# A change to a kernel

A Trainium2 kernel in raw Bass. Each change is traced through the code before it is run; then its result is given, and at the end why.

## The inputs

From the reference program:

~~~python
kernel_name = 'mk_prb_d1_jaxref_r4_0e6463'
~~~

The reference program's inputs, by name, type and shape:

~~~text
L0_attn_x: float32 [4, 2048, 256]
L0_attn_Wq: float32 [256, 256]
L0_attn_Wk: float32 [256, 256]
L0_attn_Wv: float32 [256, 256]
L0_attn_Wo: float32 [256, 256]
L0_ffn_w_gate: float32 [704, 256]
L0_ffn_w_up: float32 [704, 256]
L0_ffn_w_down: float32 [256, 704]
~~~

## The kernel

This version passes the check below. Parts that the changes do not touch are left out, as marked.

~~~python
from contextlib import ExitStack
import numpy as np
import concourse.bass as bass
from concourse import mybir
from concourse.bass import ds
ALU = mybir.AluOpType
ACT = mybir.ActivationFunctionType
F32 = mybir.dt.float32
I32 = mybir.dt.int32
BF16 = mybir.dt.bfloat16
AX = mybir.AxisListType
P = 128
BATCH, SEQ, DIM, HEADS, INNER = 4, 2048, 256, 16, 704
HEAD = DIM // HEADS
KT = DIM // P
GROUP = 512
GT = GROUP // P
TILES = BATCH * SEQ // P
GROUPS = BATCH * SEQ // GROUP
HG = 4
HGS = HEADS // HG
GU = 2 * INNER
IT = -(-INNER // P)
FP4_BLOCK = 16
FP4_DOWN = 1.0 - 2.0 ** -21
LN_EPS = 1e-5
MASK = -3.0e38
PARTS = 3
TERMS_Q = (0, 1, 2, 0, 1, 0)
TERMS_K = (0, 0, 0, 1, 1, 2)
TERMS = len(TERMS_Q)
ROWS = TERMS * HEAD
ROWS_M = ROWS + PARTS
VW = 2 * HEAD
QB = SEQ // GROUP
KB = SEQ // P
ITERS = HGS * BATCH
OUTW = HG * HEAD
OT = GT * OUTW
class Chain:
    def __init__(self, eng, sem):
        self.eng, self.sem, self.base, self.n = eng, sem, 0, 0
    def enter(self, base):
        self.base, self.n = base, 0
# ... lines 45 to 48 left out
def await_on(sp, passed, sem, value):
    sp.wait_ge(sem, value)
    sp.sem_inc(passed, 1)
def fp4(nc, link, src, out, amax, scale, inv, scaled, magic):
    shape = [src.shape[0], src.shape[1] // FP4_BLOCK, FP4_BLOCK]
    def blocks(ap):
        return ap.rearrange("p (n b) -> p n b", b=FP4_BLOCK)
    def spread(ap):
        return ap.unsqueeze(2).broadcast_to(shape)
    link(nc.vector.tensor_reduce(amax, blocks(src), AX.X, ALU.max, apply_absolute_value=True))
# ... lines 59 to 68 left out
def norm_ffn_qkv(nc, d, x_all, woT, identf):
    with ExitStack() as ctx:
        def sb(name, shape, dtype=F32):
            return ctx.enter_context(nc.sbuf_tensor(name, shape, dtype))
        def sem(name):
            return ctx.enter_context(nc.semaphore(name))
        gu = ctx.enter_context(nc.psum_tensor("gu", [P, 2, 3 * 512], F32))
        misc = ctx.enter_context(nc.psum_tensor("misc", [P, 2, 512], F32))
# ... lines 77 to 93 left out
        scale = sb("scale", [P, 64])
# ... lines 95 to 134 left out
        sp_passed = sem("sp_passed1")
# ... lines 136 to 141 left out
        BANK_JOBS = len(job_no) // 2
        assert len(job_no) % 2 == 0
        w_jobs = [("gu", k, r) for k in range(KT) for r in (0, 4, 8)] + [("down", i, 0) for i in (0, 2, 4, 5)]
        def wait_full(eng, g, job):
            n = job_no[job]
            eng.wait_ge(bank_full[n % 2], g * BANK_JOBS + n // 2 + 1)
        def wait_taken(eng, g, job):
            n = job_no[job]
            eng.wait_ge(bank_free[n % 2], g * BANK_JOBS + n // 2 + 2)
        @block.sync
        def _(sp):
            sp.dma_start(wgu_raw, d["w_gu"].rearrange("(r p) k -> p r k", p=P)).then_inc(w_loaded, 16)
            sp.dma_start(wd_raw[:], d["w_down"].rearrange("(r p) k -> p r k", p=P)).then_inc(w_loaded, 16)
            sp.dma_start(identf[:], d["identf"]).then_inc(w_loaded, 16)
            sp.dma_start(wqkvT[:], d["wqkvT"].rearrange("(t p) n -> p t n", p=P)).then_inc(w_loaded, 16)
            sp.dma_start(woT[:], d["woT"].rearrange("(t p) n -> p t n", p=P)).then_inc(w_loaded, 16)
            xr = d["x"].rearrange("(t p) k -> p t k", p=P)
            for g in range(GROUPS):
                sp.dma_start(x_all[:, g * GT:(g + 1) * GT, :], xr[:, g * GT:(g + 1) * GT, :]).then_inc(x_loaded, 16)
            with sp.Fori(0, GROUPS) as g:
                await_on(sp, sp_passed, rope_ready, g + 1)
                sp.dma_start(cs[:, 0, :], d["cos"][:, ds(g * GROUP, GROUP)]).then_inc(cs_loaded, 16)
                sp.dma_start(cs[:, 1, :], d["sin"][:, ds(g * GROUP, GROUP)]).then_inc(cs_loaded, 16)
                for p, (ready, start) in enumerate(((part1_ready, 0), (part2_ready, 0), (part3_ready, 1))):
                    await_on(sp, sp_passed, ready, g + 1 + start)
                    for half in range(2):
                        for f in range(4):
                            dst = d["qkp"][p, f // 2, 2 * (f % 2) + half, ds(g, 1)].rearrange("a r c -> (a r) c")
                            sp.dma_start(dst, parts[64 * half:64 * half + 64, p, f, :]).then_inc(parts_stored, 16)
                for t in (GT - 2, GT - 1):
                    wait_taken(sp, g, ("v", t))
                    sp.sem_inc(sp_passed, 1)
                sp.dma_start(d["vscr"][:, ds(g, 1)].rearrange("h g p c -> p (h g) c"),
                             vt[:].rearrange("p h t a b -> p h (t a b)")).then_inc(v_stored, 16)
            await_on(sp, sp_passed, parts_stored, GROUPS * PARTS * 8 * 16 + 1)
            await_on(sp, sp_passed, v_stored, GROUPS * 16 + 1)
# ... lines 178 to 245 left out
        def _(act):
            for n, (kind, a, r0) in enumerate(w_jobs):
                act.wait_ge(w_turned, n + 1)
                if kind == "gu":
                    w = min(4, GU // P - r0) * P
                    nc.scalar.copy(wguT[:, a, r0 * P:r0 * P + w], misc[:, n % 2, 0:w]).then_inc(w_taken[n % 2], 1)
                elif a < 4:
                    nc.scalar.copy(wdT[:, a:a + 2, :], misc[:, n % 2, :].rearrange("p (a b) -> p a b", a=2)
                                   ).then_inc(w_taken[n % 2], 1)
                else:
                    w = min(P, INNER - a * P)
                    nc.scalar.copy(wdT[0:w, a, :], misc[0:w, n % 2, 0:DIM]).then_inc(w_taken[n % 2], 1)
            act.wait_ge(var_ready, 1)
            nc.scalar.activation(std[:], var[:], ACT.Sqrt).then_inc(std_ready, 1)
            def norm(g, t):
                nc.scalar.activation(xn[:, t, :], x_all[:, ds(g * GT + t, 1), :].rearrange("p a b -> p (a b)"),
                                     ACT.Identity, scale=rstd[:, ds(g * GT + t, 1)],
                                     bias=nmr[:, ds(g * GT + t, 1)]).then_inc(xn_ready, 1)
            act.wait_ge(ln_ready, 1)
            for t in range(GT):
                norm(0, t)
            def group(g, more):
                for kind, t in kinds:
                    if kind == "down":
                        continue
                    if kind == "gu":
                        act.wait_ge(gu_full, g * GT + t + 1)
                        nc.scalar.activation(silu[:, t % 2, :], gu[:, t % 2, 0:INNER], ACT.Silu).then_inc(silu_ready, 1)
                        if t == 1 and more:
                            wait_full(act, g, ("x", GT - 1))
                            for u in range(GT):
                                norm(g + 1, u)
                        continue
                    n = job_no[kind, t]
                    bank = misc[:, n % 2, :]
                    wait_full(act, g, (kind, t))
                    if kind == "x":
                        dst, src = xT[:, :, t * P:(t + 1) * P], bank.rearrange("p (k c) -> p k c", c=P)
                    elif kind == "qk":
                        if t == 0:
                            act.wait_ge(rest_ready, g + 1)
                        dst, src = raw[:, t, :], bank
                    elif kind == "v":
                        if t == 0:
                            act.wait_ge(v_stored, g * 16 + 1)
                        dst = vt[:, :, t, :, 0:HEAD]
                        src = bank[:, 0:DIM].rearrange("p (g h e) -> p g h e", g=HGS, h=HG)
                    elif kind == "h0":
                        dst, src = hT[:, t % 2, 0:4, :], bank.rearrange("p (k c) -> p k c", c=P)
                    else:
                        dst = hT[:, t % 2, 4:IT, :]
                        src = bank[:, 0:(IT - 4) * P].rearrange("p (k c) -> p k c", c=P)
                    nc.scalar.copy(dst, src).then_inc(bank_free[n % 2], 1)
            with act.Fori(0, GROUPS - 1) as g:
                group(g, True)
            group(GROUPS - 1, False)
        @block.gpsimd
        def _(pool):
            nc.gpsimd.memset(vt[:], 1.0).then_inc(pads_set, 1)
            for s, n in ((bank_free[0], 1), (bank_free[1], 1), (gu_free, 2), (rope_ready, 1), (rest_ready, 1),
                         (part3_ready, 1), (parts_stored, 1), (v_stored, 1)):
                pool.sem_inc(s, n)
            wide = [P, 4, GROUP]
            with pool.Fori(0, GROUPS) as g:
                pool.wait_ge(turn_ready, g + 1)
                pool.wait_ge(cs_loaded, g * 32 + 32)
                nc.gpsimd.tensor_tensor(raw[:], raw[:], cs[:, 0, :].unsqueeze(1).broadcast_to(wide),
                                        ALU.mult).then_inc(pool_chain, 1)
                nc.gpsimd.tensor_tensor(turned[:], turned[:], cs[:, 1, :].unsqueeze(1).broadcast_to(wide),
                                        ALU.mult).then_inc(pool_chain, 1)
                pool.wait_ge(pool_chain, g * 2 + 2)
                nc.gpsimd.tensor_tensor(raw[:], raw[:], turned[:], ALU.add).then_inc(rope_ready, 1)
                pool.wait_ge(part1_ready, g + 1)
                nc.gpsimd.tensor_tensor(turned[:], raw[:], parts[:, 0, :, :], ALU.subtract).then_inc(rest_ready, 1)
                pool.wait_ge(part2_ready, g + 1)
                nc.gpsimd.tensor_tensor(parts[:, 2, :, :], turned[:], parts[:, 1, :, :],
                                        ALU.subtract).then_inc(part3_ready, 1)
        @block.vector
        def _(dve):
# ... lines 325 to 371 left out
            def add_down(g, t):
                n = job_no["down", t]
                wait_full(dve, g, ("down", t))
                xt = x_all[:, ds(g * GT + t, 1), :].rearrange("p a b -> p (a b)")
                nc.vector.tensor_tensor(xt, misc[:, n % 2, 0:DIM], xt, ALU.add).then_inc(bank_free[n % 2], 1)
            quantise_x(0)
            first = link.n
            per_group = FP4_LINKS * (GT + 1)
            def group(g, more):
                link.enter(g * per_group + first)
                wait_taken(dve, g, ("qk", 2))
# ... lines 383 to 385 left out
                nc.vector.stream_shuffle(turned[:].rearrange("p a b -> p (a b)"), raw[:].rearrange("p a b -> p (a b)"),
                                         [i ^ (HEAD // 2) for i in range(32)]).then_inc(turn_ready, 1)
                hidden(g, 0)
                hidden(g, 1)
# ... lines 390 to 406 left out
def attention_plan():
    tiles, n = [], 0
    for qb in range(QB):
        for j in range(GT):
            for c in range(qb):
                for h in range(HG):
                    tiles.append(("tile", n, qb, j, c, h, 1, GROUP))
                    n += 1
            heads = (4, 2, 1, 1)[j]
            for h in range(0, HG, heads):
                tiles.append(("tile", n, qb, j, qb, h, heads, (j + 1) * P))
                n += 1
        tiles.append(("top", qb))
    events, rows, since = [], [], 0
    for t in tiles:
        events.append(t)
        if t[0] == "top":
            rows += [("row", t[1], j) for j in range(GT)]
            since = 0
        else:
            since += 1
            if rows and since >= 3:
                events.append(rows.pop(0))
    steps = [(qb, kb, kb - 4 * qb if kb >= 4 * qb else None) for qb in range(QB) for kb in range(4 * qb + 4)]
    weight = [GT if j is None else GT - j for _, _, j in steps]
    total, wait = sum(weight), sum(weight[:4])
    plan, done, at, out = [], 0, 0, []
    for n, (qb, kb, j) in enumerate(steps):
        plan.append(("scores", n, qb, kb, j))
        if n:
            plan.append(("weigh", n - 1, *steps[n - 1]))
        plan += out
        out = [("out", qb - 1)] if kb == 0 and n else []
        done += weight[n]
        upto = len(events) * max(0, done - wait) // (total - wait)
        plan += events[at:upto]
        at = upto
    plan += [("weigh", n, *steps[n])] + rows + [("out", QB - 1)]
    return plan, len(steps), sum(t[0] == "tile" for t in tiles)
def attention(nc, d, identf):
    plan, STEPS, MAX_TILES = attention_plan()
    assert MAX_TILES % 2 == 0
    PAIRS = 2 * STEPS
    ROW_JOBS = QB * GT
    last_step = {e[2]: e[1] for e in plan if e[0] == "scores"}
    first_tile = {}
    for e in plan:
        if e[0] == "tile":
            first_tile.setdefault(e[2], e[1])
    last_tile = {e[2]: e[1] for e in plan if e[0] == "tile"}
    with ExitStack() as ctx:
        def sb(name, shape, dtype=F32):
            return ctx.enter_context(nc.sbuf_tensor(name, shape, dtype))
        def sem(name):
            return ctx.enter_context(nc.semaphore(name))
        score = ctx.enter_context(nc.psum_tensor("score", [P, 4, GROUP], F32))
        acc = ctx.enter_context(nc.psum_tensor("acc", [P, GROUP], F32))
        tile = ctx.enter_context(nc.psum_tensor("tile", [P, 2, GROUP], F32))
        side = ctx.enter_context(nc.psum_tensor("side", [P, GROUP], F32))
        qs = [sb(f"qs{i}", [P, HG, SEQ], BF16) for i in range(2)]
        ks = [sb(f"ks{i}", [P, HG, SEQ], BF16) for i in range(2)]
        vs = [sb(f"vs{i}", [P, QB, GT, HG, VW]) for i in range(2)]
        prob = sb("prob", [P, 4, 2, GROUP])
        top = sb("top", [P, GT, HG, QB])
        topm = sb("topm", [P, GT * HG])
        rest = sb("rest", [P, GT * HG])
        top_parts = sb("top_parts", [P, QB, GT * HG, PARTS], BF16)
        acc_sb = sb("acc_sb", [P, GROUP])
        recip = sb("recip", [P, GT * HG])
        ot = sb("ot", [P, 2, GT * HG, HEAD])
        identb = sb("identb", [P, P], BF16)
        masks_f = sb("masks_f", [P, 2, P])
        masks = sb("masks_b", [P, 2, P], BF16)
        masks_loaded = sem("masks_loaded")
        consts_ready = sem("consts_ready")
        q_loaded = [[sem(f"q_loaded{i}_{c}") for c in range(QB)] for i in range(2)]
        k_loaded = [[sem(f"k_loaded{i}_{c}") for c in range(QB)] for i in range(2)]
        v_loaded = [sem("v_loaded0"), sem("v_loaded1")]
        scores_ready = sem("scores_ready")
        probs_ready = sem("probs_ready")
        pv_done = sem("pv_done")
        acc_taken = sem("acc_taken")
        tile_full = sem("tile_full")
        tile_taken = sem("tile_taken")
        dve_links = sem("dve_links")
        top_ready = sem("top_ready")
        row_full = sem("row_full")
        row_taken = sem("row_taken")
        out_full = sem("out_full")
        out_ready = sem("out_ready")
        out_stored = [sem("out_stored0"), sem("out_stored1")]
        sp_passed = sem("sp_passed2")
        block = ctx.enter_context(nc.Block())
        @block.sync
        def _(sp):
            sp.dma_start(masks_f[:], d["masks"].rearrange("m p c -> p m c")).then_inc(masks_loaded, 16)
            def stack(buf, which, terms, it, c, loaded):
                for n, part in enumerate(terms):
                    src = d["qkp"][part, which].rearrange("h g r c -> (h g) r c")[ds(it * QB + c, 1)]
                    sp.dma_start(buf[n * HEAD:(n + 1) * HEAD, :, c * GROUP:(c + 1) * GROUP],
                                 src.rearrange("a (h e) c -> e (a h) c", e=HEAD)).then_inc(loaded, 16)
            def v_load(par, it):
                src = d["vscr"].rearrange("h g p c -> (h g) p c")[ds(it * QB, QB)]
                sp.dma_start(vs[par][:].rearrange("p g t h e -> p g (t h e)"),
                             src.rearrange("g p c -> p g c")).then_inc(v_loaded[par], 16)
            for it in range(2):
                for c in range(QB):
                    stack(qs[it], 0, TERMS_Q, it, c, q_loaded[it][c])
                    stack(ks[it], 1, TERMS_K, it, c, k_loaded[it][c])
                v_load(it, it)
            def store(it, qb):
                await_on(sp, sp_passed, out_ready, it * QB + qb + 1)
                dst = d["oscr"].rearrange("h g p c -> (h g) p c")[ds(it * QB + qb, 1)]
                sp.dma_start(dst.rearrange("a p c -> (a p) c"),
                             ot[:, qb % 2].rearrange("p t e -> p (t e)")).then_inc(out_stored[qb % 2], 16)
            def iteration(it, par, more):
                for qb in range(QB):
                    if more:
                        await_on(sp, sp_passed, scores_ready, it * PAIRS + 2 * last_step[qb] + 2)
                        stack(qs[par], 0, TERMS_Q, it + 2, qb, q_loaded[par][qb])
                    if qb:
                        store(it, qb - 1)
                if more:
                    for c in range(QB):
                        stack(ks[par], 1, TERMS_K, it + 2, c, k_loaded[par][c])
                    await_on(sp, sp_passed, pv_done, it * STEPS + STEPS + 2)
                    v_load(par, it + 2)
                store(it, QB - 1)
            with sp.Fori(0, ITERS // 2 - 1) as i:
                iteration(i * 2, 0, True)
                iteration(i * 2 + 1, 1, True)
            iteration(ITERS - 2, 0, False)
            iteration(ITERS - 1, 1, False)
            await_on(sp, sp_passed, out_stored[0], ITERS * QB // 2 * 16 + 1)
            await_on(sp, sp_passed, out_stored[1], ITERS * QB // 2 * 16 + 1)
        @block.tensor
        def _(pe):
            pe.wait_ge(consts_ready, 4)
            def max_tile(it, i, par, e):
                _, n, qb, j, c, h0, heads, width = e
                if first_tile[qb] == n:
                    pe.wait_ge(q_loaded[par][qb], i * (TERMS * 16) + TERMS * 16)
                    pe.wait_ge(k_loaded[par][qb], i * (TERMS * 16) + TERMS * 16)
                pe.wait_ge(tile_taken, it * MAX_TILES + n + 1)
                q0, k0 = (GT * qb + j) * P, c * GROUP
                for h in range(heads):
                    mm = nc.tensor.matmul(tile[:, n % 2, h * width:(h + 1) * width],
                                          qs[par][0:ROWS, h0 + h, q0:q0 + P], ks[par][0:ROWS, h0 + h, k0:k0 + width],
                                          start=(h == 0), stop=True, skip_group_check=True)
                if c == qb:
                    for h in range(heads):
                        mm = nc.tensor.matmul(tile[:, n % 2, (h + 1) * width - P:(h + 1) * width], identb[:],
                                              masks[:, 0, :], start=False, stop=True, skip_group_check=True)
                mm.then_inc(tile_full, 1)
            def side_free(it, before):
                if before[0] == "row":
                    pe.wait_ge(row_taken, (it + 1) * ROW_JOBS + GT * before[1] + before[2] + 1)
                else:
                    pe.wait_ge(acc_taken, it * QB + before[1] + 2)
                    pe.wait_ge(out_ready, it * QB + before[1] + 1)
            def max_row(it, qb, j):
                pe.wait_ge(top_ready, it * QB + qb + 1)
                for h in range(HG):
                    mm = nc.tensor.matmul(side[ROWS:ROWS_M, h * P:(h + 1) * P], top_parts[:, qb, j * HG + h, :],
                                          identb[:], start=True, stop=True)
                mm.then_inc(row_full, 1)
            def scores(it, par, e):
                _, n, qb, kb, j = e
                if kb == 0:
                    pe.wait_ge(row_taken, it * ROW_JOBS + GT * (qb + 1))
                off = 0 if j is None else j * P
                width = GROUP - off
                for pair in range(2):
                    k = 2 * n + pair
                    pe.wait_ge(probs_ready, it * PAIRS + k + 1)
                    for u in range(2):
                        h = 2 * pair + u
                        bank = score[:, 2 * (k % 2) + u, :]
                        mm = nc.tensor.matmul(bank[:, 0:width], ks[par][0:ROWS_M, h, kb * P:(kb + 1) * P],
                                              qs[par][0:ROWS_M, h, qb * GROUP + off:(qb + 1) * GROUP],
                                              start=True, stop=True)
                        if j is not None:
                            mm = nc.tensor.matmul(bank[:, 0:P], identb[:], masks[:, 1, :], start=False, stop=True,
                                                  skip_group_check=True)
                    mm.then_inc(scores_ready, 1)
            def weigh(it, i, par, e):
                _, n, qb, kb, j = e
                if n == 0:
                    pe.wait_ge(v_loaded[par], i * 16 + 16)
                if kb == 0:
                    pe.wait_ge(acc_taken, it * QB + qb + 1)
                pe.wait_ge(probs_ready, it * PAIRS + 2 * n + 2 + 2)
                off = 0 if j is None else j * P
                for h in range(HG):
                    mm = nc.tensor.matmul(acc[h * VW:(h + 1) * VW, off:GROUP], vs[par][:, kb // GT, kb % GT, h, :],
                                          prob[:, (2 * n + h // 2) % 4, h % 2, 0:GROUP - off],
                                          start=(kb == 0), stop=True, skip_group_check=True)
                mm.then_inc(pv_done, 1)
            def out_turn(it, qb):
                pe.wait_ge(acc_taken, it * QB + qb + 2)
                for t in range(GT):
                    mm = nc.tensor.transpose(side[:, t * P:(t + 1) * P], acc_sb[:, t * P:(t + 1) * P], identf[:])
                mm.then_inc(out_full, 1)
            before = None
            for e in plan:
# ... lines 612 to 616 left out
                    max_row(0, e[1], e[2])
                    before = e
            def iteration(it, i, par, more):
                before = ("row", -1, GT - 1)
                for e in plan:
                    if e[0] == "scores":
                        scores(it, par, e)
                    elif e[0] == "weigh":
                        weigh(it, i, par, e)
                    elif e[0] == "out":
                        side_free(it, before)
                        out_turn(it, e[1])
                        before = e
                    elif more and e[0] == "tile":
                        max_tile(it + 1, i + par, 1 - par, e)
                    elif more and e[0] == "row":
                        side_free(it, before)
                        max_row(it + 1, e[1], e[2])
                        before = e
                pe.wait_ge(out_ready, it * QB + QB)
            with pe.Fori(0, ITERS // 2 - 1) as i:
                iteration(i * 2, i, 0, True)
                iteration(i * 2 + 1, i, 1, True)
            iteration(ITERS - 2, ITERS // 2 - 1, 0, True)
            iteration(ITERS - 1, ITERS // 2 - 1, 1, False)
        @block.scalar
        def _(act):
            def exponentials(it, e):
                _, n, qb, kb, j = e
                width = GROUP if j is None else GROUP - j * P
                act.wait_ge(pv_done, it * STEPS + n + 1)
                for pair in range(2):
                    k = 2 * n + pair
                    act.wait_ge(scores_ready, it * PAIRS + k + 1)
                    nc.scalar.activation(prob[:, k % 4, :, 0:width], score[:, 2 * (k % 2):2 * (k % 2) + 2, 0:width],
                                         ACT.Exp, scale=HEAD ** -0.5).then_inc(probs_ready, 1)
            def take_acc(it, e):
                act.wait_ge(pv_done, it * STEPS + e[1] + 1 + 2)
                nc.scalar.copy(acc_sb[:], acc[:]).then_inc(acc_taken, 1)
            def take_row(it, par, qb, j):
                act.wait_ge(row_full, it * ROW_JOBS + GT * qb + j + 1)
                q0 = (GT * qb + j) * P
                nc.scalar.copy(qs[par][ROWS:ROWS_M, :, q0:q0 + P],
                               side[ROWS:ROWS_M, :].rearrange("p (h q) -> p h q", h=HG)).then_inc(row_taken, 1)
            for e in plan:
                if e[0] == "row":
                    take_row(0, 0, e[1], e[2])
            def iteration(it, par, more):
                for e in plan:
                    if e[0] == "scores":
                        exponentials(it, e)
                    elif e[0] == "weigh" and e[1] == last_step[e[2]]:
                        take_acc(it, e)
                    elif more and e[0] == "row":
                        take_row(it + 1, 1 - par, e[1], e[2])
            with act.Fori(0, ITERS // 2 - 1) as i:
                iteration(i * 2, 0, True)
                iteration(i * 2 + 1, 1, True)
            iteration(ITERS - 2, 0, True)
            iteration(ITERS - 1, 1, False)
        @block.gpsimd
        def _(pool):
            for s, n in ((probs_ready, 2), (pv_done, 2), (acc_taken, 1), (tile_taken, 2), (out_stored[0], 1),
                         (out_stored[1], 1)):
                pool.sem_inc(s, n)
            for par in range(2):
                nc.gpsimd.memset(ks[par][ROWS:P, :, :], 1.0).then_inc(consts_ready, 1)
        @block.vector
        def _(dve):
            link = Chain(dve, dve_links)
            TOP_LINKS, OUT_LINKS = 4 * QB, QB
            nc.vector.tensor_copy(identb[:], identf[:]).then_inc(consts_ready, 1)
            dve.wait_ge(masks_loaded, 16)
            nc.vector.tensor_copy(masks[:], masks_f[:]).then_inc(consts_ready, 1)
            def reduce_tile(it, e):
                _, n, qb, j, c, h0, heads, width = e
                dve.wait_ge(tile_full, it * MAX_TILES + n + 1)
                nc.vector.tensor_reduce(top[:, j, h0:h0 + heads, c],
                                        tile[:, n % 2, 0:heads * width].rearrange("p (h k) -> p h k", h=heads),
                                        AX.X, ALU.max).then_inc(tile_taken, 1)
            def maxima(it, qb):
                dve.wait_ge(tile_taken, it * MAX_TILES + last_tile[qb] + 1 + 2)
                part = top_parts[:, qb]
                link(nc.vector.tensor_reduce(topm[:], top[:, :, :, 0:qb + 1].rearrange("p j h c -> p (j h) c"),
                                             AX.X, ALU.max, negate=True))
                link(nc.vector.tensor_copy(part[:, :, 0], topm[:]))
                link(nc.vector.tensor_tensor(rest[:], topm[:], part[:, :, 0], ALU.subtract))
                link(nc.vector.tensor_copy(part[:, :, 1], rest[:]))
                nc.vector.tensor_tensor(part[:, :, 2], rest[:], part[:, :, 1], ALU.subtract).then_inc(top_ready, 1)
            def normalise(it, qb):
                dve.wait_ge(out_full, it * QB + qb + 1)
                sums = side[:].rearrange("p (t e) -> p t e", e=VW)
                link(nc.vector.reciprocal(recip[:], sums[:, :, HEAD]))
                dve.wait_ge(out_stored[qb % 2], it * (QB // 2 * 16) + qb // 2 * 16 + 1)
                nc.vector.tensor_tensor(ot[:, qb % 2], sums[:, :, 0:HEAD],
                                        recip[:].unsqueeze(2).broadcast_to([P, GT * HG, HEAD]),
                                        ALU.mult).then_inc(out_ready, 1)
            for e in plan:
                if e[0] == "tile":
                    reduce_tile(0, e)
                elif e[0] == "top":
                    maxima(0, e[1])
            def iteration(it, more):
                link.enter(it * (TOP_LINKS + OUT_LINKS) + TOP_LINKS)
                for e in plan:
                    if e[0] == "out":
                        normalise(it, e[1])
                    elif more and e[0] == "tile":
                        reduce_tile(it + 1, e)
                    elif more and e[0] == "top":
                        maxima(it + 1, e[1])
                assert link.n == OUT_LINKS + TOP_LINKS * more
            with dve.Fori(0, ITERS // 2 - 1) as i:
                iteration(i * 2, True)
                iteration(i * 2 + 1, True)
            iteration(ITERS - 2, True)
            iteration(ITERS - 1, False)
def out_projection(nc, d, x_all, woT, identf, out):
    PAIR = 2 * GT
    with ExitStack() as ctx:
        def sb(name, shape, dtype=F32):
            return ctx.enter_context(nc.sbuf_tensor(name, shape, dtype))
        def sem(name):
            return ctx.enter_context(nc.semaphore(name))
        turned = ctx.enter_context(nc.psum_tensor("o_turned", [P, 2, 512], F32))
        prod = ctx.enter_context(nc.psum_tensor("o_prod", [P, 2, 512], F32))
# ... lines 743 to 751 left out
        sp_passed = sem("sp_passed3")
        block = ctx.enter_context(nc.Block())
        @block.sync
        def _(sp):
            rows = out.rearrange("(g t p) k -> g p t k", t=GT, p=P)
            def load(g, par):
                for h in range(HGS):
                    src = d["oscr"][h, ds(g, 1)].rearrange("a p (t e) -> p (a t) e", e=OUTW)
                    sp.dma_start(att[par][:, :, h * OUTW:(h + 1) * OUTW], src).then_inc(att_loaded[par], 16)
            load(0, 0)
            load(1, 1)
            def pair(i, more):
                for par in range(2):
                    if more:
                        await_on(sp, sp_passed, turn_full, i * PAIR + GT * (par + 1) + 2)
                        load(i * 2 + 2 + par, par)
                    await_on(sp, sp_passed, prod_taken, i * PAIR + GT * (par + 1) + 2)
                    sp.dma_start(rows[ds(i * 2 + par, 1)].rearrange("a p t k -> p (a t) k"), y[par][:]
                                 ).then_inc(y_stored[par], 16)
            with sp.Fori(0, GROUPS // 2 - 1) as i:
                pair(i, True)
            pair(GROUPS // 2 - 1, False)
            await_on(sp, sp_passed, y_stored[0], GROUPS // 2 * 16 + 1)
            await_on(sp, sp_passed, y_stored[1], GROUPS // 2 * 16 + 1)
        @block.tensor
        def _(pe):
            def turn(i, t):
                par = t // GT
                if t % GT == 0:
                    pe.wait_ge(att_loaded[par], i * (16 * HGS) + 16 * HGS)
                pe.wait_ge(turn_taken, i * PAIR + t + 1)
                for k in range(KT):
                    mm = nc.tensor.transpose(turned[:, t % 2, k * P:(k + 1) * P],
                                             att[par][:, t % GT, k * P:(k + 1) * P], identf[:])
                mm.then_inc(turn_full, 1)
            def project(i, t):
                pe.wait_ge(turn_taken, i * PAIR + t + 1 + 2)
                pe.wait_ge(prod_taken, i * PAIR + t + 1)
                for k in range(KT):
                    mm = nc.tensor.matmul(prod[:, t % 2, 0:DIM], attT[:, t % 2, k * P:(k + 1) * P], woT[:, k, :],
                                          start=(k == 0), stop=(k == KT - 1))
                mm.then_inc(prod_full, 1)
            with pe.Fori(0, GROUPS // 2) as i:
                for t in range(PAIR):
                    turn(i, t)
                    if t:
                        project(i, t - 1)
                project(i, PAIR - 1)
        @block.scalar
        def _(act):
            with act.Fori(0, GROUPS // 2) as i:
                for t in range(PAIR):
                    act.wait_ge(turn_full, i * PAIR + t + 1 + 2)
                    act.wait_ge(prod_full, i * PAIR + t + 1)
                    nc.scalar.copy(attT[:, t % 2, :], turned[:, t % 2, 0:DIM]).then_inc(turn_taken, 1)
        @block.gpsimd
        def _(pool):
            for s, n in ((turn_full, 2), (turn_taken, 2), (prod_full, 2), (prod_taken, 2), (y_stored[0], 1),
                         (y_stored[1], 1)):
                pool.sem_inc(s, n)
        @block.vector
        def _(dve):
            with dve.Fori(0, GROUPS // 2) as i:
                for t in range(PAIR):
                    par = t // GT
                    if t % GT == 0:
                        dve.wait_ge(y_stored[par], i * 16 + 1)
                    dve.wait_ge(prod_full, i * PAIR + t + 1 + 2)
                    nc.vector.tensor_tensor(y[par][:, t % GT, :], prod[:, t % 2, 0:DIM],
                                            x_all[:, ds(i * PAIR + t, 1), :].rearrange("p a b -> p (a b)"),
                                            ALU.add).then_inc(prod_taken, 1)
def program(nc, d, out):
    d["qkp"] = nc.dram_tensor("qkp", [PARTS, 2, HGS, GROUPS, OUTW, GROUP], BF16).ap()
    d["vscr"] = nc.dram_tensor("vscr", [HGS, GROUPS, P, GT * HG * VW], F32).ap()
    d["oscr"] = nc.dram_tensor("oscr", [HGS, GROUPS, P, OT], F32).ap()
    with nc.sbuf_tensor("x_all", [P, TILES, DIM], F32) as x_all, nc.sbuf_tensor("woT_sb", [P, KT, DIM], F32) as woT, \
            nc.sbuf_tensor("identf_sb", [P, P], F32) as identf:
# ... lines 829 to 831 left out
def constants():
# ... lines 833 to 836 left out
    cos = np.cos(angle).astype(np.float32).T[dim % half]
    sin = np.sin(angle).astype(np.float32).T[dim % half] * np.where(dim < half, -1, 1).astype(np.float32)[:, None]
    row, col = np.indices((P, P))
    masks = np.stack([np.where(col <= row, 0.0, MASK), np.where(col >= row, 0.0, MASK)]).astype(np.float32)
    return {"cos": np.tile(cos, (1, BATCH)), "sin": np.tile(sin, (1, BATCH)).astype(np.float32), "masks": masks,
            "identf": np.eye(P, dtype=np.float32)}
def kernel(L0_attn_x, L0_attn_Wq, L0_attn_Wk, L0_attn_Wv, L0_attn_Wo, L0_ffn_w_gate, L0_ffn_w_up, L0_ffn_w_down):
    from concourse import bacc
    from concourse.bass_utils import run_bass_kernel_spmd
    a = {
        "x": np.asarray(L0_attn_x).reshape(BATCH * SEQ, DIM),
        "wqkvT": np.concatenate([np.asarray(w).T for w in (L0_attn_Wq, L0_attn_Wk, L0_attn_Wv)], axis=1),
        "woT": np.asarray(L0_attn_Wo).T,
        "w_gu": np.concatenate([np.asarray(L0_ffn_w_gate), np.asarray(L0_ffn_w_up)], axis=0),
        "w_down": np.asarray(L0_ffn_w_down),
    }
    a.update(constants())
    a = {k: np.ascontiguousarray(v) for k, v in a.items()}
    nc = bacc.Bacc("TRN2", target_bir_lowering=False, num_devices=1)
    d = {k: nc.dram_tensor(f"in_{k}", v.shape, mybir.dt.from_np(v.dtype), kind="ExternalInput").ap()
         for k, v in a.items()}
    out = nc.dram_tensor("out", (BATCH * SEQ, DIM), F32, kind="ExternalOutput").ap()
    program(nc, d, out)
    r = run_bass_kernel_spmd(nc, [{f"in_{k}": v for k, v in a.items()}], core_ids=[0])
    return r.results[0]["out"].reshape(BATCH, SEQ, DIM)
~~~

## The check

Each version is built for the chip and then run in the instruction-level simulator with its race detector on. The run must end, and the outputs must be finite and agree with the reference within bounds. A version can fail by a data race, a semaphore race, a deadlock, NaN or inf, wrong values, a read of memory that it has not written, or a refusal by the build. The simulator fills memory that was never written with NaN and refuses most reads of bytes that still belong to an earlier tile.

## Change 1, to the kernel above

~~~diff
--- before.py
+++ after.py
@@ -420,35 +420,50 @@
     events, rows, since = [], [], 0
     for t in tiles:
         events.append(t)
+        since += 1
         if t[0] == "top":
             rows += [("row", t[1], j) for j in range(GT)]
             since = 0
-        else:
-            since += 1
-            if rows and since >= 3:
-                events.append(rows.pop(0))
+        elif rows and since >= 3:
+            events.append(rows.pop(0))
+    def cost(e):
+        return e[6] * e[7] + 64 if e[0] == "tile" else 0
     steps = [(qb, kb, kb - 4 * qb if kb >= 4 * qb else None) for qb in range(QB) for kb in range(4 * qb + 4)]
     weight = [GT if j is None else GT - j for _, _, j in steps]
-    total, wait = sum(weight), sum(weight[:4])
-    plan, done, at, out = [], 0, 0, []
+    total, done = sum(weight), 0
+    events_total = sum(cost(e) for e in events)
+    plan, at, spent, due = [], 0, 0, {}
     for n, (qb, kb, j) in enumerate(steps):
-        plan.append(("scores", n, qb, kb, j))
+        units = [[("scores", HG * n + h, n, qb, kb, j)] for h in range(HG)]
         if n:
-            plan.append(("weigh", n - 1, *steps[n - 1]))
-        plan += out
-        out = [("out", qb - 1)] if kb == 0 and n else []
+            units.append([("weigh", n - 1, *steps[n - 1])])
+        if kb == 0 and n:
+            due[n + 1] = ("out", qb - 1)
+        if n in due:
+            units[-1].append(due[n])
+        for u, unit in enumerate(units):
+            plan += unit
+            upto = events_total * (done + weight[n] * (u + 1) / len(units)) / total
+            while at < len(events) and spent + cost(events[at]) / 2 <= upto:
+                spent += cost(events[at])
+                plan.append(events[at])
+                at += 1
         done += weight[n]
-        upto = len(events) * max(0, done - wait) // (total - wait)
-        plan += events[at:upto]
-        at = upto
-    plan += [("weigh", n, *steps[n])] + rows + [("out", QB - 1)]
+    plan += [("weigh", n, *steps[n])] + events[at:] + rows + [("out", QB - 1)]
     return plan, len(steps), sum(t[0] == "tile" for t in tiles)
+def slot_free(it, n, per_iteration, slots):
+    if n >= slots:
+        return it * per_iteration + n + 1
+    last = max(m for m in range(per_iteration - slots, per_iteration) if m % slots == n)
+    return it * per_iteration + last - per_iteration + 1 + slots
 def attention(nc, d, identf):
     plan, STEPS, MAX_TILES = attention_plan()
     assert MAX_TILES % 2 == 0
-    PAIRS = 2 * STEPS
+    HEAD_STEPS = HG * STEPS
+    DIAG_HEADS = QB * GT * HG
+    SCORE_SLOTS, TILE_SLOTS, PROB_SLOTS = 3, 3, 2 * HG
     ROW_JOBS = QB * GT
-    last_step = {e[2]: e[1] for e in plan if e[0] == "scores"}
+    last_step = {e[2]: e[1] for e in plan if e[0] == "weigh"}
     first_tile = {}
     for e in plan:
         if e[0] == "tile":
@@ -459,14 +474,14 @@
             return ctx.enter_context(nc.sbuf_tensor(name, shape, dtype))
         def sem(name):
             return ctx.enter_context(nc.semaphore(name))
-        score = ctx.enter_context(nc.psum_tensor("score", [P, 4, GROUP], F32))
+        score = ctx.enter_context(nc.psum_tensor("score", [P, SCORE_SLOTS, GROUP], F32))
         acc = ctx.enter_context(nc.psum_tensor("acc", [P, GROUP], F32))
-        tile = ctx.enter_context(nc.psum_tensor("tile", [P, 2, GROUP], F32))
+        tile = ctx.enter_context(nc.psum_tensor("tile", [P, TILE_SLOTS, GROUP], F32))
         side = ctx.enter_context(nc.psum_tensor("side", [P, GROUP], F32))
         qs = [sb(f"qs{i}", [P, HG, SEQ], BF16) for i in range(2)]
         ks = [sb(f"ks{i}", [P, HG, SEQ], BF16) for i in range(2)]
         vs = [sb(f"vs{i}", [P, QB, GT, HG, VW]) for i in range(2)]
-        prob = sb("prob", [P, 4, 2, GROUP])
+        prob = sb("prob", [P, PROB_SLOTS, GROUP])
         top = sb("top", [P, GT, HG, QB])
         topm = sb("topm", [P, GT * HG])
         rest = sb("rest", [P, GT * HG])
@@ -475,19 +490,21 @@
         recip = sb("recip", [P, GT * HG])
         ot = sb("ot", [P, 2, GT * HG, HEAD])
         identb = sb("identb", [P, P], BF16)
-        masks_f = sb("masks_f", [P, 2, P])
-        masks = sb("masks_b", [P, 2, P], BF16)
-        masks_loaded = sem("masks_loaded")
+        mask = sb("mask", [P, GROUP])
+        mask_loaded = sem("mask_loaded")
         consts_ready = sem("consts_ready")
         q_loaded = [[sem(f"q_loaded{i}_{c}") for c in range(QB)] for i in range(2)]
         k_loaded = [[sem(f"k_loaded{i}_{c}") for c in range(QB)] for i in range(2)]
         v_loaded = [sem("v_loaded0"), sem("v_loaded1")]
         scores_ready = sem("scores_ready")
         probs_ready = sem("probs_ready")
+        mask_done = sem("mask_done")
         pv_done = sem("pv_done")
         acc_taken = sem("acc_taken")
         tile_full = sem("tile_full")
         tile_taken = sem("tile_taken")
+        dve_passed = sem("dve_passed")
+        pool_passed = sem("pool_passed")
         dve_links = sem("dve_links")
         top_ready = sem("top_ready")
         row_full = sem("row_full")
@@ -499,7 +516,7 @@
         block = ctx.enter_context(nc.Block())
         @block.sync
         def _(sp):
-            sp.dma_start(masks_f[:], d["masks"].rearrange("m p c -> p m c")).then_inc(masks_loaded, 16)
+            sp.dma_start(mask[:], d["mask"]).then_inc(mask_loaded, 16)
             def stack(buf, which, terms, it, c, loaded):
                 for n, part in enumerate(terms):
                     src = d["qkp"][part, which].rearrange("h g r c -> (h g) r c")[ds(it * QB + c, 1)]
@@ -515,20 +532,25 @@
                     stack(ks[it], 1, TERMS_K, it, c, k_loaded[it][c])
                 v_load(it, it)
             def store(it, qb):
-                await_on(sp, sp_passed, out_ready, it * QB + qb + 1)
+                await_on(sp, sp_passed, out_ready, it * QB + qb + 2)
                 dst = d["oscr"].rearrange("h g p c -> (h g) p c")[ds(it * QB + qb, 1)]
                 sp.dma_start(dst.rearrange("a p c -> (a p) c"),
                              ot[:, qb % 2].rearrange("p t e -> p (t e)")).then_inc(out_stored[qb % 2], 16)
             def iteration(it, par, more):
                 for qb in range(QB):
+                    if more and qb == QB - 1:
+                        for c in range(QB - 1):
+                            await_on(sp, sp_passed, scores_ready, it * HEAD_STEPS + HG * (last_step[qb - 1] + GT * (c + 1) + 1))
+                            stack(ks[par], 1, TERMS_K, it + 2, c, k_loaded[par][c])
+                            if c == 0:
+                                store(it, qb - 1)
                     if more:
-                        await_on(sp, sp_passed, scores_ready, it * PAIRS + 2 * last_step[qb] + 2)
+                        await_on(sp, sp_passed, scores_ready, it * HEAD_STEPS + HG * (last_step[qb] + 1))
                         stack(qs[par], 0, TERMS_Q, it + 2, qb, q_loaded[par][qb])
-                    if qb:
+                    if 0 < qb < QB - 1 or (qb and not more):
                         store(it, qb - 1)
                 if more:
-                    for c in range(QB):
-                        stack(ks[par], 1, TERMS_K, it + 2, c, k_loaded[par][c])
+                    stack(ks[par], 1, TERMS_K, it + 2, QB - 1, k_loaded[par][QB - 1])
                     await_on(sp, sp_passed, pv_done, it * STEPS + STEPS + 2)
                     v_load(par, it + 2)
                 store(it, QB - 1)
@@ -541,29 +563,25 @@
             await_on(sp, sp_passed, out_stored[1], ITERS * QB // 2 * 16 + 1)
         @block.tensor
         def _(pe):
-            pe.wait_ge(consts_ready, 4)
+            pe.wait_ge(consts_ready, 3)
             def max_tile(it, i, par, e):
                 _, n, qb, j, c, h0, heads, width = e
                 if first_tile[qb] == n:
                     pe.wait_ge(q_loaded[par][qb], i * (TERMS * 16) + TERMS * 16)
                     pe.wait_ge(k_loaded[par][qb], i * (TERMS * 16) + TERMS * 16)
-                pe.wait_ge(tile_taken, it * MAX_TILES + n + 1)
+                pe.wait_ge(tile_taken, slot_free(it, n, MAX_TILES, TILE_SLOTS))
                 q0, k0 = (GT * qb + j) * P, c * GROUP
                 for h in range(heads):
-                    mm = nc.tensor.matmul(tile[:, n % 2, h * width:(h + 1) * width],
+                    mm = nc.tensor.matmul(tile[:, n % TILE_SLOTS, h * width:(h + 1) * width],
                                           qs[par][0:ROWS, h0 + h, q0:q0 + P], ks[par][0:ROWS, h0 + h, k0:k0 + width],
                                           start=(h == 0), stop=True, skip_group_check=True)
-                if c == qb:
-                    for h in range(heads):
-                        mm = nc.tensor.matmul(tile[:, n % 2, (h + 1) * width - P:(h + 1) * width], identb[:],
-                                              masks[:, 0, :], start=False, stop=True, skip_group_check=True)
                 mm.then_inc(tile_full, 1)
             def side_free(it, before):
                 if before[0] == "row":
                     pe.wait_ge(row_taken, (it + 1) * ROW_JOBS + GT * before[1] + before[2] + 1)
                 else:
                     pe.wait_ge(acc_taken, it * QB + before[1] + 2)
-                    pe.wait_ge(out_ready, it * QB + before[1] + 1)
+                    pe.wait_ge(out_ready, it * QB + before[1] + 2)
             def max_row(it, qb, j):
                 pe.wait_ge(top_ready, it * QB + qb + 1)
                 for h in range(HG):
@@ -571,35 +589,30 @@
                                           identb[:], start=True, stop=True)
                 mm.then_inc(row_full, 1)
             def scores(it, par, e):
-                _, n, qb, kb, j = e
-                if kb == 0:
+                _, k, n, qb, kb, j = e
+                h = k % HG
+                if kb == 0 and h == 0:
                     pe.wait_ge(row_taken, it * ROW_JOBS + GT * (qb + 1))
                 off = 0 if j is None else j * P
                 width = GROUP - off
-                for pair in range(2):
-                    k = 2 * n + pair
-                    pe.wait_ge(probs_ready, it * PAIRS + k + 1)
-                    for u in range(2):
-                        h = 2 * pair + u
-                        bank = score[:, 2 * (k % 2) + u, :]
-                        mm = nc.tensor.matmul(bank[:, 0:width], ks[par][0:ROWS_M, h, kb * P:(kb + 1) * P],
-                                              qs[par][0:ROWS_M, h, qb * GROUP + off:(qb + 1) * GROUP],
-                                              start=True, stop=True)
-                        if j is not None:
-                            mm = nc.tensor.matmul(bank[:, 0:P], identb[:], masks[:, 1, :], start=False, stop=True,
-                                                  skip_group_check=True)
-                    mm.then_inc(scores_ready, 1)
+                pe.wait_ge(probs_ready, slot_free(it, k, HEAD_STEPS, SCORE_SLOTS))
+                nc.tensor.matmul(score[:, k % SCORE_SLOTS, 0:width], ks[par][0:ROWS_M, h, kb * P:(kb + 1) * P],
+                                 qs[par][0:ROWS_M, h, qb * GROUP + off:(qb + 1) * GROUP],
+                                 start=True, stop=True).then_inc(scores_ready, 1)
             def weigh(it, i, par, e):
                 _, n, qb, kb, j = e
                 if n == 0:
                     pe.wait_ge(v_loaded[par], i * 16 + 16)
                 if kb == 0:
                     pe.wait_ge(acc_taken, it * QB + qb + 1)
-                pe.wait_ge(probs_ready, it * PAIRS + 2 * n + 2 + 2)
+                if j is None:
+                    pe.wait_ge(probs_ready, it * HEAD_STEPS + HG * (n + 1) + SCORE_SLOTS)
+                else:
+                    pe.wait_ge(mask_done, it * DIAG_HEADS + HG * (GT * qb + j + 1))
                 off = 0 if j is None else j * P
                 for h in range(HG):
                     mm = nc.tensor.matmul(acc[h * VW:(h + 1) * VW, off:GROUP], vs[par][:, kb // GT, kb % GT, h, :],
-                                          prob[:, (2 * n + h // 2) % 4, h % 2, 0:GROUP - off],
+                                          prob[:, (HG * n + h) % PROB_SLOTS, 0:GROUP - off],
                                           start=(kb == 0), stop=True, skip_group_check=True)
                 mm.then_inc(pv_done, 1)
             def out_turn(it, qb):
@@ -617,7 +630,8 @@
                     max_row(0, e[1], e[2])
                     before = e
             def iteration(it, i, par, more):
-                before = ("row", -1, GT - 1)
+                pe.wait_ge(row_taken, (it + 1) * ROW_JOBS)
+                before = ("out", -1)
                 for e in plan:
                     if e[0] == "scores":
                         scores(it, par, e)
@@ -633,7 +647,6 @@
                         side_free(it, before)
                         max_row(it + 1, e[1], e[2])
                         before = e
-                pe.wait_ge(out_ready, it * QB + QB)
             with pe.Fori(0, ITERS // 2 - 1) as i:
                 iteration(i * 2, i, 0, True)
                 iteration(i * 2 + 1, i, 1, True)
@@ -642,14 +655,13 @@
         @block.scalar
         def _(act):
             def exponentials(it, e):
-                _, n, qb, kb, j = e
+                _, k, n, qb, kb, j = e
                 width = GROUP if j is None else GROUP - j * P
-                act.wait_ge(pv_done, it * STEPS + n + 1)
-                for pair in range(2):
-                    k = 2 * n + pair
-                    act.wait_ge(scores_ready, it * PAIRS + k + 1)
-                    nc.scalar.activation(prob[:, k % 4, :, 0:width], score[:, 2 * (k % 2):2 * (k % 2) + 2, 0:width],
-                                         ACT.Exp, scale=HEAD ** -0.5).then_inc(probs_ready, 1)
+                if k % HG == 0:
+                    act.wait_ge(pv_done, it * STEPS + n + 1)
+                act.wait_ge(scores_ready, it * HEAD_STEPS + k + 1)
+                nc.scalar.activation(prob[:, k % PROB_SLOTS, 0:width], score[:, k % SCORE_SLOTS, 0:width],
+                                     ACT.Exp, scale=HEAD ** -0.5).then_inc(probs_ready, 1)
             def take_acc(it, e):
                 act.wait_ge(pv_done, it * STEPS + e[1] + 1 + 2)
                 nc.scalar.copy(acc_sb[:], acc[:]).then_inc(acc_taken, 1)
@@ -676,26 +688,41 @@
             iteration(ITERS - 1, 1, False)
         @block.gpsimd
         def _(pool):
-            for s, n in ((probs_ready, 2), (pv_done, 2), (acc_taken, 1), (tile_taken, 2), (out_stored[0], 1),
-                         (out_stored[1], 1)):
+            for s, n in ((probs_ready, SCORE_SLOTS), (pv_done, 2), (acc_taken, 1), (tile_taken, TILE_SLOTS),
+                         (out_ready, 1), (out_stored[0], 1), (out_stored[1], 1)):
                 pool.sem_inc(s, n)
             for par in range(2):
                 nc.gpsimd.memset(ks[par][ROWS:P, :, :], 1.0).then_inc(consts_ready, 1)
+            with pool.Fori(0, ITERS) as it:
+                for e in plan:
+                    if e[0] == "scores" and e[5] is not None:
+                        pool.wait_ge(probs_ready, it * HEAD_STEPS + e[1] + 1 + SCORE_SLOTS)
+                        pool.sem_inc(pool_passed, 1)
+                        block_probs = prob[:, e[1] % PROB_SLOTS, 0:P]
+                        nc.gpsimd.affine_select(out=block_probs, in_=block_probs, compare_op=ALU.is_ge, fill=0.0,
+                                                base=0, pattern=[[1, P]], channel_multiplier=-1).then_inc(mask_done, 1)
         @block.vector
         def _(dve):
             link = Chain(dve, dve_links)
             TOP_LINKS, OUT_LINKS = 4 * QB, QB
             nc.vector.tensor_copy(identb[:], identf[:]).then_inc(consts_ready, 1)
-            dve.wait_ge(masks_loaded, 16)
-            nc.vector.tensor_copy(masks[:], masks_f[:]).then_inc(consts_ready, 1)
+            dve.wait_ge(mask_loaded, 16)
             def reduce_tile(it, e):
                 _, n, qb, j, c, h0, heads, width = e
                 dve.wait_ge(tile_full, it * MAX_TILES + n + 1)
-                nc.vector.tensor_reduce(top[:, j, h0:h0 + heads, c],
-                                        tile[:, n % 2, 0:heads * width].rearrange("p (h k) -> p h k", h=heads),
-                                        AX.X, ALU.max).then_inc(tile_taken, 1)
+                bank = tile[:, n % TILE_SLOTS, :]
+                if c < qb:
+                    nc.vector.tensor_reduce(top[:, j, h0, c:c + 1], bank, AX.X, ALU.max).then_inc(tile_taken, 1)
+                    return
+                dve.sem_inc(dve_passed, 1)
+                for h in range(heads):
+                    head = bank[:, h * width:(h + 1) * width]
+                    last = nc.vector.tensor_tensor_reduce(
+                        out=head, in0=head, in1=mask[:, GROUP - width:GROUP],
+                        scale=1.0, scalar=MASK, op0=ALU.add, op1=ALU.max, accum_out=top[:, j, h0 + h, c:c + 1])
+                last.then_inc(tile_taken, 1)
             def maxima(it, qb):
-                dve.wait_ge(tile_taken, it * MAX_TILES + last_tile[qb] + 1 + 2)
+                dve.wait_ge(tile_taken, it * MAX_TILES + last_tile[qb] + 1 + TILE_SLOTS)
                 part = top_parts[:, qb]
                 link(nc.vector.tensor_reduce(topm[:], top[:, :, :, 0:qb + 1].rearrange("p j h c -> p (j h) c"),
                                              AX.X, ALU.max, negate=True))
@@ -837,8 +864,8 @@
     cos = np.cos(angle).astype(np.float32).T[dim % half]
     sin = np.sin(angle).astype(np.float32).T[dim % half] * np.where(dim < half, -1, 1).astype(np.float32)[:, None]
     row, col = np.indices((P, P))
-    masks = np.stack([np.where(col <= row, 0.0, MASK), np.where(col >= row, 0.0, MASK)]).astype(np.float32)
-    return {"cos": np.tile(cos, (1, BATCH)), "sin": np.tile(sin, (1, BATCH)).astype(np.float32), "masks": masks,
+    mask = np.concatenate([np.zeros((P, GROUP - P)), np.where(col <= row, 0.0, MASK)], axis=1).astype(np.float32)
+    return {"cos": np.tile(cos, (1, BATCH)), "sin": np.tile(sin, (1, BATCH)).astype(np.float32), "mask": mask,
             "identf": np.eye(P, dtype=np.float32)}
 def kernel(L0_attn_x, L0_attn_Wq, L0_attn_Wk, L0_attn_Wv, L0_attn_Wo, L0_ffn_w_gate, L0_ffn_w_up, L0_ffn_w_down):
     from concourse import bacc
~~~

### Trace

1. Hunks in order.
- `attention_plan`: scores become one event per head, events are spread by cost, and `due` places `out`. `slot_free` is new.
- Constants: 3 score slots, 3 tile slots, 8 prob slots; `last_step` is taken from "weigh" events.
- Buffers: PSUM `score`/`tile`, SBUF `prob`, and `mask` for `masks_f`/`masks`. Semaphores `mask_done`, `dve_passed` and `pool_passed` are added.
- SP: `out_ready` is offset by 1, and ks chunks 0..2 reload earlier.
- PE: `consts_ready` 3, mask matmuls removed, new slots and waits, side waits moved to the iteration start.
- ACT: one exp per head.
- Pool: new initial counts and an `affine_select` loop.
- DVE: `tensor_tensor_reduce` with `mask`.
- Host: `mask`.

2. PSUM space. score 3 + acc 1 + tile 3 + side 1 = 8 banks of 2 KiB, exactly the 16 KiB per partition. In SBUF, `prob` stays 16384 bytes, and mask gives 2048 for the former 1024 + 512, a growth of 512. The large tensors are x_all 65536, qs 32768, ks 32768, vs 16384 and prob 16384, so far below the limit.

3. Plan indices. A score tuple is `("scores", k, n, qb, kb, j)`. PE and ACT unpack six fields, and Pool tests `e[5]`, which is j. `last_step` reads "weigh" tuples `(n, qb, kb, j)`, giving e[2]=qb, e[1]=n and the values 3, 11, 23, 39. `since` counts as before, because "top" resets it to 0. Remaining events are appended before `rows`, so rows keep FIFO order and none are lost.

4. Tile slots. MAX_TILES = 16·(0+1+2+3) + 4·11 = 140. Does the wrap hold, as 140 % 3 = 2? The last users are slot 0: 138, slot 1: 139, slot 2: 137. `slot_free(it,0)` = 140it+2, n=1 gives 140it+3, n=2 gives 140it+1. With initial 3, count 142 at it=1 means tiles 0..138 are taken, 143 means all, and 141 means 0..137. n=3 waits 140it+4, meaning tile 0 of this iteration is taken. Middle n=70 waits for 71, i.e. tile 67. At it=0 the single increment of 3 meets the first three. DVE cannot add before `tile_full`, so no second source competes.

5. Score slots. HEAD_STEPS = 160, 160 % 3 = 1. Last users: slot 0: 159, slot 1: 157, slot 2: 158. The waits are 160it+3, +1, +2, and k=3 waits 160it+4. At it=1 the k=0 wait of 163 covers head 159. k=159 waits 160it+160, head 156, the same slot 0. All match.

6. Prob slots. 160 % 8 = 0, so step n holds slots 4(n%2)..+3. ACT waits `pv_done` 40it+n+1 at k%4==0. With initial 2 this means weigh n-2 has completed. Heads 1..3 follow on the same queue. At it=1, n=0 the wait 41 covers step 38, the last user of slots 0..3.

7. Masking order on Pool. For diagonal head k, Pool waits `probs_ready` ≥ 160it+k+4, which is that head's exp. Weigh waits `mask_done` ≥ 64it + 4(4qb+j+1): qb=0, j=0 gives 4; qb=2, j=1 gives 40; qb=3, j=3 gives 64. Pool masks in plan order, so those are exactly the four heads. Columns beyond P, written only by ACT, are ordered through Pool's wait. Each Pool instruction touches another slot, or reuses one after weigh, so the Q7 cores share no stale bytes. prob is in SBUF, which Pool may access.

8. Mask values. prob has keys on partitions and queries on columns, and its first P columns are the diagonal block. The select keeps column − partition ≥ 0, i.e. q ≥ k, and fills 0 elsewhere, as the old `masks[:,1]` did. Could exp of a not-yet-masked score overflow? That needs (score − causal max)·0.25 above about 88. HEAD=16 products of ordinary inputs are unlikely to reach that, and a select would replace even inf. A small residual risk remains.

9. The max side. in0 is PSUM and in1 is SBUF: one PSUM tensor input, fp32 output, legal. `mask[:, GROUP-width:GROUP]` puts the triangle on the last 128 columns. j=1 has 2 heads of 256, j=0 has 4 of 128; each fits 512. Start value MASK is below every score, and MASK plus a score stays finite. Do four instructions with one `then_inc` leave earlier heads uncovered? The Vector queue is strict FIFO and, per the Trainium skill's VectorE page, an ordinary next op starts only after the pipe drains, so the last head's completion covers the preceding heads. `maxima` waits 140it+last_tile+4, past that completion, before reading `top`.

10. PSUM bits. Each tile starts with start=True on h=0, and later heads write disjoint columns whose bits are clear, so they overwrite. The DVE in-place write changes no bits. Removing the mask matmuls leaves the last data matmul holding `tile_full`.

11. Constants. `consts_ready` gets one from identb and two from memsets, equal to 3. DVE waits `mask_loaded` 16 before its first mask read. No printed reader of `masks` remains; `program` is partly left out and is not judged.

12. Side bank. The end wait on `out_ready` is removed. At iteration start PE waits `row_taken` (it+1)·16, and the first side event, with before=("out",-1), waits `acc_taken` 4it+1 and `out_ready` 4it+1. With the new initial 1 this means all four outs of it-1 were normalised. `store` and `side_free` both use +2 consistently. Can DVE raise `out_ready` before Pool does? Its first increment follows `out_full`, and the first side event of iteration 0 already required Pool's 1; hence the counts are ordered.

13. Early ks reload. c=0 waits 160it+4·(23+4+1), steps 0..27 scored; qb=3 reads kb 0..3 in steps 24..27. c=2 waits step count 36, c=3 follows count 40. Max tiles in this iteration read ks[1-par], and those on ks[par] ran an iteration earlier. Stores remain 0,1,2,3 on both branches. qs reloads wait for all four heads, 4·(last_step+1).

14. Deadlock. Score k=4n+3 needs exp 4n, which needs weigh n-2, already behind it on PE. Early tiles of it+1 need loads SP issues during it-1, whose waits concern scores, `pv_done` and outs of it-1 only. normalise(3) needs store 1, reached at scores of step 23. normalise(0) of the next iteration needs store 2, in the c==0 branch. Each wait points backwards in plan order.

15. Reuse of top_parts and acc_sb. maxima(it+1,qb) follows tiles that PE issues after max_row(it,·). acc_sb is overwritten only after a later block's final weigh, behind `out_turn`. The left-out prelude lines 612–616 are not judged.

16. Weighing. The riskiest new access is Pool's in-place select on `prob` between ACT's exp and PE's weigh. It is closed by `pe.wait_ge(mask_done, it * DIAG_HEADS + HG * (GT * qb + j + 1))`. Next is the non-dividing slot wrap, closed by `slot_free`. No printed line yields a fault, and the forecast is a pass, with residual doubt in the builder's treatment of the new instructions.

Verdict before the run: it passes the check (chance of passing: 84 in 100).

### Result

The version produced NaN or inf.

~~~text
NonfiniteError: dt.float32@score_set:[[1536, 128], [1, 512]]_acted has 35 nonfinite elements, 0.05340576171875%
~~~

## Trying a fix

The message names the exp output read from `score`: partition step 1536 is 3 slots of 512, and 35 of 128·512 elements are 0.0534%. Step 8 raised this overflow but dismissed it. At width 512 only j=0 among the diagonal blocks matches. `maxima` takes the maximum over causal keys, so a later key's score can exceed it; a gap times 0.25 above about 88 makes exp infinite. Removing the matmul with `masks[:, 1, :]` from `scores` exposed this. Pool's fill comes after the exp, too late for the check. A repair must lower those scores before ACT reads them. PE already owns the slot, so no semaphore is needed; a non-causal maximum could underflow valid rows. The max side masks before reducing and needs no repair.

~~~diff
--- before.py
+++ after.py
@@ -492,4 +492,5 @@
         identb = sb("identb", [P, P], BF16)
         mask = sb("mask", [P, GROUP])
+        mask_b = sb("mask_b", [P, P], BF16)
         mask_loaded = sem("mask_loaded")
         consts_ready = sem("consts_ready")
@@ -564,5 +565,5 @@
         @block.tensor
         def _(pe):
-            pe.wait_ge(consts_ready, 3)
+            pe.wait_ge(consts_ready, 4)
             def max_tile(it, i, par, e):
                 _, n, qb, j, c, h0, heads, width = e
@@ -597,7 +598,11 @@
                 width = GROUP - off
                 pe.wait_ge(probs_ready, slot_free(it, k, HEAD_STEPS, SCORE_SLOTS))
-                nc.tensor.matmul(score[:, k % SCORE_SLOTS, 0:width], ks[par][0:ROWS_M, h, kb * P:(kb + 1) * P],
-                                 qs[par][0:ROWS_M, h, qb * GROUP + off:(qb + 1) * GROUP],
-                                 start=True, stop=True).then_inc(scores_ready, 1)
+                mm = nc.tensor.matmul(score[:, k % SCORE_SLOTS, 0:width], ks[par][0:ROWS_M, h, kb * P:(kb + 1) * P],
+                                      qs[par][0:ROWS_M, h, qb * GROUP + off:(qb + 1) * GROUP],
+                                      start=True, stop=True)
+                if j is not None:
+                    mm = nc.tensor.matmul(score[:, k % SCORE_SLOTS, 0:P], mask_b[:], identb[:], start=False,
+                                          stop=True, skip_group_check=True)
+                mm.then_inc(scores_ready, 1)
             def weigh(it, i, par, e):
                 _, n, qb, kb, j = e
@@ -708,4 +713,5 @@
             nc.vector.tensor_copy(identb[:], identf[:]).then_inc(consts_ready, 1)
             dve.wait_ge(mask_loaded, 16)
+            nc.vector.tensor_copy(mask_b[:], mask[:, GROUP - P:GROUP]).then_inc(consts_ready, 1)
             def reduce_tile(it, e):
                 _, n, qb, j, c, h0, heads, width = e
~~~

The matmul with `mask_b` as stationary operand and `identb` as moving operand adds the transposed triangle: zero where key ≤ query, otherwise about -3e38, which stays finite in bf16. Exp then gives 0. `scores_ready` sits on the last matmul, and `consts_ready` reaches 4 from two copies and two memsets. SBUF grows by 256 bytes per partition. Pool's select and its count stay, now repeating zeros. The remaining risk is a fault in those Pool or `tensor_tensor_reduce` lines that the first stop hid. Chance of passing: 83 in 100.

The patched version passed the check.

The run confirms that bounding diagonal scores before exp removes the nonfinite values; the patched version was not run on a chip. The patch cures the fault, but gives up moving the diagonal score mask off PE. Pool's select now rewrites zeros, and `weigh` still waits on `mask_done`. With the mask back on PE, the select could be dropped and `weigh` could wait on `probs_ready` alone; that would not replace the patch. No hunk was tested alone.

## Why change 1 failed

The deciding rule, no inf on the way, comes from the check and the message; the missing bound comes from the code. Before the change, `masks[:, 1, :]` was added on PE before `scores_ready` rose, so exp never saw a future key's raw score. On a chip the inf would likely be overwritten by `fill=0.0` before `weigh`, leaving the output right. Not run.

The trace in hindsight. Step 8 went wrong. It asked the right question, computed the right threshold, then closed it with "unlikely to reach that, and a select would replace even inf". The first half assumed input sizes that no printed line gives. The second ignored that the check also fails an inf in an intermediate, so a later overwrite does not help. Step 16's "No printed line yields a fault" rests on that dismissal and is false too.

An early query's maximum is taken over very few keys, which should have made a large gap to a later key look plausible.

Step 9 leans on the pipe drain to show that earlier heads have finished. The Trainium skill's VectorE page warns that the drain is no visibility fence and that an op that is not held starts earlier. That support was weak, though the same instructions stand in the patched version, which passed. The slot, `ks` reload and `out_ready` counts recount correctly.

To carry over. When a softmax mask moves from before exp to after it while the subtracted maximum stays masked, treat the masked-out scores as unbounded and ask whether exp can overflow. A later select does not satisfy a check on intermediates.
